# A change to a kernel

A Trainium2 kernel in Tile. Each change is traced through the code before it is run; then its result is given, and at the end why.

## The inputs

From the reference program:

~~~python
kernel_name = 'mk_gnn_resnorm_d1_gnn_r8_bc10ac'
def setup_inputs(seed: int=0):
    np.random.seed(seed)
    _w = jnp.asarray
    def _rec_inputs():
        import jax
        import jax.numpy as jnp
        _gk = jax.random.key(seed)
        x = -0.0008691 + 1 * jax.random.normal(jax.random.fold_in(_gk, 1), (6250, 128), jnp.float32)
        src = jax.random.randint(jax.random.fold_in(_gk, 2), (100000,), 0, 6250, jnp.int32)
        dst = jax.random.randint(jax.random.fold_in(_gk, 3), (100000,), 0, 6250, jnp.int32)
        _o = jnp.argsort(dst, stable=True)
        src = src[_o]
        dst = dst[_o]
        edge_type_2 = jax.random.randint(jax.random.fold_in(_gk, 12), (100000,), 0, 2, jnp.int32)
        return (x, src, dst, edge_type_2)
    x, src, dst, edge_type_2 = _rec_inputs()
    def _L0_gnn_setup():
        import jax, jax.numpy as jnp
        import numpy as np
        IN_DIM = 128
        OUT_DIM = 128
        N_NODES = 1250
        N_EDGES = 80000
        key = jax.random.key(seed)
        ks = jax.random.split(key, 9)
        X = jax.random.normal(ks[0], (N_NODES, IN_DIM), dtype=jnp.float32)
        edge_index = jax.random.randint(ks[1], (2, N_EDGES), 0, N_NODES, dtype=jnp.int64)
        edge_types = jax.random.randint(ks[2], (N_EDGES,), 0, 2, dtype=jnp.int64)
        s = 1.0 / np.sqrt(IN_DIM)
        W_data = jax.random.uniform(ks[3], (OUT_DIM, IN_DIM), minval=-s, maxval=s, dtype=jnp.float32)
        b_data = jax.random.uniform(ks[4], (OUT_DIM,), minval=-s, maxval=s, dtype=jnp.float32)
        W_control = jax.random.uniform(ks[5], (OUT_DIM, IN_DIM), minval=-s, maxval=s, dtype=jnp.float32)
        b_control = jax.random.uniform(ks[6], (OUT_DIM,), minval=-s, maxval=s, dtype=jnp.float32)
        W_self = jax.random.uniform(ks[7], (OUT_DIM, IN_DIM), minval=-s, maxval=s, dtype=jnp.float32)
        b_self = jax.random.uniform(ks[8], (OUT_DIM,), minval=-s, maxval=s, dtype=jnp.float32)
        return {'X': X, 'edge_index': edge_index, 'edge_types': edge_types, 'W_data': W_data, 'b_data': b_data, 'W_control': W_control, 'b_control': b_control, 'W_self': W_self, 'b_self': b_self}
    _L0_gnn_all = _L0_gnn_setup()
    _L0_gnn_in = {k: v for k, v in _L0_gnn_all.items() if k in ('W_data', 'b_data', 'W_control', 'b_control', 'W_self', 'b_self')}
    del _L0_gnn_all
    return {'x': x, 'src': src, 'dst': dst, 'edge_type_2': edge_type_2, 'L0_gnn_W_data': _L0_gnn_in['W_data'], 'L0_gnn_b_data': _L0_gnn_in['b_data'], 'L0_gnn_W_control': _L0_gnn_in['W_control'], 'L0_gnn_b_control': _L0_gnn_in['b_control'], 'L0_gnn_W_self': _L0_gnn_in['W_self'], 'L0_gnn_b_self': _L0_gnn_in['b_self']}
~~~

## The kernel

This version passes the check below. Parts that the changes do not touch are left out, as marked.

~~~python
from contextlib import ExitStack
from math import prod
import concourse.bass as bass
import concourse.tile as tile
from concourse import mybir
from concourse.bass import ds
from concourse.masks import make_identity
from concourse._compat import with_exitstack
F32 = mybir.dt.float32
BF16 = mybir.dt.bfloat16
I32 = mybir.dt.int32
AF = mybir.ActivationFunctionType
ALU = mybir.AluOpType
AX = mybir.AxisListType
SP = mybir.EngineType.SP
ACT = mybir.EngineType.Activation
PSUM = bass.MemoryType.PSUM
DRAM = bass.MemoryType.DRAM
P = 128
D = 128
D3 = 3 * D
N = 6250
E = 100000
NB = 49
NP = NB * P
EPS = 1e-05
BAD = 1e6
WN = 160
KT = 21
WIN = KT * P
GROUPS = [1, 2] + [4] * 8
NW = sum(GROUPS)
R = 32
W4 = WN - P
NT = 2 * NB
NS = 25
LIST = 64
EL = 6
BASE = 128.0
NGB = -(-(N - NW * WN) // P)
GT = [-(-(min(P, N - NW * WN - P * i) * 17) // P) + 1 for i in range(NGB)]
NBD = -(-(NW + NGB) // 16) * 16
RH = 4
RL = E // (125 * RH)
class Buf:
    def __init__(self, plan, pool, shape, dtype, name, bufs=1, room=None):
        self.pool, self.shape, self.dtype, self.name, self.bufs, self.room = (
            pool, shape, dtype, name, bufs, room)
        plan.rings.setdefault(name, []).append(self)
        self.users, self.keys, self.tile = [], {}, None
    @property
    def t(self):
        if self.tile is None:
            if self.room is None:
                self.tile = self.pool.tile(self.shape, self.dtype, name=self.name, bufs=self.bufs)
            else:
                p, *dims = self.shape
                t = self.pool.tile([p, self.room], self.dtype, name=self.name, bufs=self.bufs)
                names = "abcd"[: len(dims)]
                sizes = dict(zip(names, dims))
                self.tile = t[:, : prod(dims)].rearrange(
                    f"p ({' '.join(names)}) -> p {' '.join(names)}", **sizes)
        return self.tile
class Op:
    __slots__ = ("alts", "due", "lat", "deps", "after", "left", "ready", "start", "end", "out",
                 "index", "engine")
    def __init__(self, alts, due, lat):
        self.alts, self.due, self.lat = alts, due, lat
        self.deps, self.after, self.out = [], [], []
class Plan:
    SEM = 0.12
    OTHER = 0.5
    def __init__(self):
        self.ops, self.rings = [], {}
    def add(self, engine, dur, fn, due, r=(), w=(), lat=0.0):
        alts = engine if isinstance(engine, list) else [(engine, dur, fn)]
        op = Op(alts, due, lat)
        op.index = len(self.ops)
        self.ops.append(op)
        deps = set()
        for items, writes in ((r, False), (w, True)):
            for item in items:
                b, key = item if isinstance(item, tuple) else (item, None)
                for k, (ws, rs) in b.keys.items():
                    if key is None or k is None or k == key:
                        deps.update(ws)
                        if writes:
                            deps.update(rs)
                if writes and key is None:
                    b.keys = {}
                ws, rs = b.keys.setdefault(key, ([], []))
                if writes:
                    b.keys[key] = ([op], [])
                else:
                    rs.append(op)
                if not b.users or b.users[-1] is not op:
                    b.users.append(op)
        deps.discard(op)
        op.deps = list(deps)
        return op
    def since(self, op, engine):
        return op.ready + (0.0 if op.alts[0][0] == engine else self.OTHER)
    def run(self):
# ... lines 104 to 123 left out
        def offer(op):
            for e, _, _ in op.alts:
                lists.setdefault(e, []).append(op)
                free.setdefault(e, 0.0)
# ... lines 128 to 132 left out
        while len(order) < n:
# ... lines 134 to 144 left out
            if best is None:
                raise ValueError(self.stuck())
            t0, _, e, op = best
            dur, fn = next((d, f) for a, d, f in op.alts if a == e)
            op.start, op.end, op.engine = t0, t0 + dur, e
            free[e] = op.end
            for a, _, _ in op.alts:
                lists[a].remove(op)
            order.append((t0, len(order), op, fn))
            for o in op.out:
                if op in o.deps:
                    same = op.lat == 0 and all(a == e for a, _, _ in o.alts)
                    o.ready = max(o.ready, op.end + (0.0 if same else op.lat + self.SEM))
                    o.left -= 1
                if op in o.after:
                    o.ready = max(o.ready, op.start)
                    o.left -= 1
                if not o.left:
# ... lines 163 to 169 left out
        done = lambda o: o.left == -1 or hasattr(o, "start")
# ... lines 171 to 181 left out
def split(n, parts):
    return [n // parts + (i < n % parts) for i in range(parts)]
@with_exitstack
def kernel_body(ctx, tc, x, xt, edges, w, bias, out):
    nc = tc.nc
    const = ctx.enter_context(tc.tile_pool(name="const", bufs=1))
    total = const.tile([1, 1], I32, name="total")
    with ExitStack() as main:
        sums_over_windows(main, tc, x, xt, edges, w, bias, out, total)
    matched = nc.values_load(total[0:1, 0:1])
    with tc.If(matched != E), ExitStack() as rest:
        sums_over_all(rest, tc, x, xt, edges, w, bias, out)
def dve(cols, rate=1.04):
    return 0.07 + cols * rate / 1000
def act(cols):
    return 0.055 + cols / 1200
def sums_over_windows(ctx, tc, x, xt, edges, w, bias, out, total):
    nc = tc.nc
    V, A, G, T, S = nc.vector, nc.scalar, nc.gpsimd, nc.tensor, nc.sync
    dram = ctx.enter_context(tc.tile_pool(name="dram", bufs=1, space=DRAM))
    const = ctx.enter_context(tc.tile_pool(name="consts", bufs=1))
    work = ctx.enter_context(tc.tile_pool(name="work", bufs=2))
    ps = ctx.enter_context(tc.tile_pool(name="ps", bufs=1, space=PSUM))
    ctx.enter_context(tc.manual_schedule())
    plan = Plan()
    add = plan.add
    table = dram.tile([NT * P, D3], BF16, name="table")
    packed = dram.tile([len(GROUPS), 2, P, NT], BF16, name="packed")
    def B(pool, shape, dtype, name, bufs=1, room=None):
        return Buf(plan, pool, shape, dtype, name, bufs, room)
    def C(shape, dtype, name):
        return Buf(plan, const, shape, dtype, name, 1)
    T0 = 36.0
    TW = 13.0
    LAT = 0.15
    r0 = C([125, RH, 1], I32, "r0")
    add("SP", 0.1, lambda: S.dma_start(
        r0.t, edges.rearrange("(p h k) c -> p h (k c)", p=125, h=RH)[:, :, 1:2]), -10.0, w=[r0],
        lat=4.0)
    w_sb = C([D, D3], F32, "w_sb")
    b1 = C([1, D3], F32, "b1")
    add("ACT", 0.1, lambda: A.dma_start(w_sb.t, w), 0.0, [], [w_sb], lat=2.5)
    add("ACT", 0.1, lambda: A.dma_start(b1.t, bias), 0.0, [], [b1], lat=2.5)
    iota_f = C([P, P], F32, "iota_f")
    add("POOL", 0.4, lambda: G.iota(iota_f.t, pattern=[[1, P]], base=0, channel_multiplier=0,
                                    allow_small_or_imprecise_dtypes=True), 0.0, w=[iota_f])
    pid = C([P, 1], F32, "pid")
    add("POOL", 0.2, lambda: G.iota(pid.t, pattern=[[0, 1]], base=0, channel_multiplier=1,
                                    allow_small_or_imprecise_dtypes=True), 0.0, w=[pid])
    def vec(due, cols, fn, r, w, rate=1.04):
        return add("DVE", dve(cols, rate), fn, due, r, w)
    bound_f = C([P, NBD], F32, "bound_f")
# ... lines 234 to 253 left out
    iota1_b = C([P, WN], BF16, "iota1_b")
# ... lines 255 to 279 left out
    vec(1.5, P, lambda: V.tensor_scalar_mul(minus.t, ident.t, -1.0), [ident], [minus])
    wbase = C([P, NW], I32, "wbase")
    add("POOL", 0.2, lambda: G.iota(wbase.t, pattern=[[WN, NW]], base=-1, channel_multiplier=0),
        0.3, w=[wbase])
    one3 = C([P, P], BF16, "one3")
    vec(0.3, P, lambda: V.memset(one3.t, 0.0), [], [one3], 0.3)
    for i in range(3):
        vec(0.3, P, lambda i=i: V.memset(one3.t[R * i : R * i + 1, :], 1.0), [], [one3], 0.3)
    counts = C([P, len(GROUPS) + NGB], F32, "counts")
    low = lambda: B(ps, [P, 512], F32, "vt", 1)
    begun = C([125, RH, NBD], F32, "begun")
    r0f = C([125, RH], F32, "r0f")
    vec(0.3, 1, lambda: V.tensor_copy(r0f.t, r0.t[:, :, 0]), [r0], [r0f])
    sh0 = [125, RH, NBD]
    vec(0.3, RH * NBD, lambda: V.tensor_tensor(
        begun.t, bound_f.t[:125, None, :].to_broadcast(sh0), r0f.t[:, :, None].to_broadcast(sh0),
        op=ALU.is_gt), [r0f, bound_f], [begun])
    row_ps = low()
    def count_rows():
        for h in range(RH):
            T.matmul(row_ps.t[:NBD, 0:1], begun.t[:, h, :], ones.t[:125], start=h == 0,
                     stop=h == RH - 1)
# ... lines 302 to 311 left out
        in_offset=bass.IndirectOffsetOnAxis(ap=row_i.t[:, 0:1], axis=0)),
# ... lines 313 to 329 left out
    for a, b, top in tops:
        vec(0.9, b - a, lambda a=a, b=b, top=top: V.tensor_scalar_min(
            first.t[:, a:b], first_ps.t[:1, a:b], float(top)), [first_ps], [(first, a)])
    def load_edges(b, n, out_, due, buf, key, engine):
        def fn():
            eng, typ = (S, SP) if engine == "SP" else (A, ACT)
            if b:
                at = nc.values_load(
                    first.t[0:1, b : b + 1], engines=(typ,), min_val=0, max_val=E - n,
                    skip_runtime_bounds_check_because="it counts edges and is held to E - n")
                src = edges[ds(at, n), :]
            else:
                src = edges[:n, :]
            eng.dma_start(out_(), src.rearrange("(p k) c -> p k c", k=n // P))
        add(engine, 1.0 if b else 0.1, fn, due, [first] if b else [], [(buf, key)], lat=2.0)
    left = C([1, D3], F32, "left")
    mid = C([1, D3], BF16, "mid")
    brows = C([P, D3], BF16, "brows")
    vec(0.2, D3, lambda: V.memset(brows.t, 0.0), [], [brows], 0.3)
    add("ACT", 0.4, lambda: A.copy(brows.t[:1], b1.t), 0.5, [b1], [brows])
    vec(0.5, D3, lambda: V.tensor_sub(left.t, b1.t, brows.t[:1]), [b1, brows], [left])
    add("ACT", 0.4, lambda: A.copy(mid.t, left.t), 0.5, [left], [mid])
    vec(0.5, D3, lambda: V.tensor_sub(brows.t[2 * R : 2 * R + 1], left.t, mid.t), [left, mid],
        [(brows, 2)])
    add("ACT", 0.4, lambda: A.copy(brows.t[R : R + 1], mid.t), 0.6, [mid], [(brows, 1)])
    evict = lambda o, src, cols, due, r, w, lat=0.0: add(
        [("ACT", act(cols), lambda: A.copy(o(), src())),
         ("DVE", dve(cols), lambda: V.tensor_copy(o(), src()))], None, None, due, r, w, lat)
    copy = lambda o, src, cols, due, r, w: add(
        [("ACT", 0.1 + cols / 1000, lambda: A.copy(o(), src())),
         ("DVE", 0.11 + cols * 0.00104, lambda: V.tensor_copy(o(), src()))], None, None, due, r, w)
    m3 = C([P, NT, D3], BF16, "m3")
    tv = table.rearrange("(b p) c -> p b c", p=P)
    table_b = Buf(plan, None, None, None, "table_b")
    packed_b = Buf(plan, None, None, None, "packed_b")
    CH = 4
    XC = 4 * WN
    MS = 1.3
    DQ = 10
    chunks = {}
    m3_key = lambda g: [(m3, (min(g, NS - 1), i)) for i in range(3)]
    for q in range(NS):
        bs = range(2 * q, min(2 * q + 2, NB))
        nb = len(bs)
        c = 2 * q // CH
        due = 4.0 + MS * q
        if c not in chunks:
            n = min(CH, NB - c * CH) * P
            chunks[c] = xa = B(work, [D, n], F32, "xc", 3, XC)
            e = ("ACT", A) if c % 2 else ("SP", S)
            add(e[0], 0.1, lambda xa=xa, c=c, n=n, e=e: e[1].dma_start(
                xa.t, xt[:, c * CH * P : c * CH * P + n]), due - 4, [], [xa], lat=3.0)
        xa = chunks[c]
        mp = B(ps, [P, 512], F32, "g", 3)
        for i, b in enumerate(bs):
            def product(i=i, b=b, c=c, xa=xa, mp=mp, q=q):
                o = mp.t[:, 256 * i : 256 * i + 256]
                at = (b - c * CH) * P
                T.matmul(o, xa.t[:, at : at + P], w_sb.t[:, : 2 * D], start=i == 0, stop=False,
                         skip_group_check=True)
                T.matmul(o, one3.t, brows.t[:, : 2 * D], start=False, stop=q < DQ,
                         skip_group_check=True)
            add("PE", 0.58, product, due, [xa, w_sb, one3, brows], [mp])
        ts = slice(4 * q, 4 * q + 2 * nb)
        n = 2 * nb * D
        pv3 = lambda mp=mp, nb=nb: mp.t[:, : 2 * nb * D].rearrange("p (t f) -> p t f", f=D)
        mv3 = lambda i, ts=ts: m3.t[:, ts, i * D : (i + 1) * D]
        if q < DQ:
# ... lines 398 to 400 left out
            add("DVE", dve(n), lambda pv3=pv3, mv3=mv3, r1=r1: V.tensor_sub(r1.t, pv3(), mv3(0)),
                due + 1.2, [mp, (m3, (q, 0))], [r1])
            add("ACT", act(n), lambda mv3=mv3, r1=r1: A.copy(mv3(1), r1.t), due + 1.8, [r1],
                [(m3, (q, 1))])
            add("DVE", dve(n), lambda mv3=mv3, r1=r1: V.tensor_sub(mv3(2), r1.t, mv3(1)),
                due + 2.4, [r1, (m3, (q, 1))], [(m3, (q, 2))])
        for i in range(3 if q >= DQ else 0):
            d = due + 0.6 + 1.2 * i
            evict(lambda mv3=mv3, i=i: mv3(i), pv3, n, d, [mp], [(m3, (q, i))])
            if i < 2:
                def less_(mp=mp, ts=ts, i=i, nb=nb):
                    for h in range(nb):
                        T.matmul(mp.t[:, 256 * h : 256 * h + 256], minus.t,
                                 m3.t[:, ts.start + 2 * h : ts.start + 2 * h + 2,
                                      i * D : (i + 1) * D],
                                 start=False, stop=i == 1, skip_group_check=True)
                add("PE", 0.11 * nb, less_, d + 0.6, [minus, (m3, (q, i))], [mp])
        e = ("ACT", A) if q % 2 else ("SP", S)
        add(e[0], 0.1, lambda ts=ts, e=e: e[1].dma_start(tv[:, ts, :], m3.t[:, ts, :]), due + 8,
            m3_key(q), [(table_b, q)], lat=3.5)
    def own(o, lhs, n):
        qs = [(j, min(R, n - R * j)) for j in range(-(-n // R))]
        for j, m in qs:
            T.matmul(o(j, m), lhs(j, m), w_sb.t[:, 2 * D :], start=False, stop=False,
                     skip_group_check=True)
        for j, m in qs:
            T.matmul(o(j, m), one3.t[:, :m], brows.t[:, 2 * D :], start=False, stop=False,
                     skip_group_check=True)
    def close(tag, n0, step, rows, sums_a, block, due):
        nw = len(sums_a)
        nb = nw + bool(block)
        m0 = rows
        xr = B(work, [P, nb, D], F32, "xr" + tag, 2, (5 if tag == "" else 1) * D)
        h = xr
        pick = lambda ap: ap[n0 : n0 + nw * step, :].rearrange("(b p) f -> p b f", p=step)[:m0]
        late = m3_key(6)
        add("SP", 0.1, lambda: S.dma_start(xr.t[:m0, :nw, :], pick(x)), due - 20, late,
            [(xr, ("x", k)) for k in range(nw)], lat=2.5)
        mb = R * len(block)
        if block:
            xb = B(work, [D, len(block), W4], F32, "xb", 2, 4 * W4)
            for j, (at, _) in enumerate(block):
                add("SP", 0.1, lambda at=at, j=j: S.dma_start(
                    xr.t[R * j : R * j + R, nw, :], x[at : at + R, :]), due - 20, late,
                    [(xr, ("x", nw + j))], lat=2.5)
                add("SP", 0.1, lambda at=at, j=j: S.dma_start(
                    xb.t[:, j, :], xt[:, at : at + R]), due - 20, late, [(xb, j)], lat=2.5)
            f = low()
            def mms():
                o = lambda j, m: f.t[R * j : R * j + R, :D]
                for j, (_, bs) in enumerate(block):
                    T.matmul(o(j, R), fold.t, bs.t, start=True, stop=False, skip_group_check=True)
                own(o, lambda j, m: xb.t[:, j, :], mb)
            add("PE", 0.6, mms, due, [xb, w_sb, one3, brows, fold] + [b for _, b in block], [f])
        mv = B(work, [P, nb, 2], F32, "mv" + tag, 2, 10)
        for k in range(nb):
            if k < nw:
                a, da = sums_a[k]
                m = m0
                s = B(work, [P, D], F32, "s", 3)
                add("ACT", act(D), lambda a=a, s=s, m=m: A.copy(s.t[:m], a.t[:m, 0:D]), da, [a],
                    [s])
                for c in (1, 2):
                    vec(da, D, lambda a=a, s=s, c=c, m=m: V.tensor_add(
                        s.t[:m], s.t[:m], a.t[:m, c * D : (c + 1) * D]), [a, s], [s])
                keys = [("x", k)]
                got, src = s, lambda s=s, m=m: s.t[:m]
            else:
                da, m = due + 1, mb
                keys = [("x", nw + j) for j in range(len(block))]
                got, src = f, lambda f=f, m=m: f.t[:m, :D]
            vec(da, D, lambda src=src, k=k, m=m: V.scalar_tensor_tensor(
                h.t[:m, k, :], src(), 0.0, xr.t[:m, k, :], op0=ALU.max, op1=ALU.add),
                [got] + [(xr, key) for key in keys], [(h, ("a", k))] + [(h, key) for key in keys])
            st = B(work, [P, 6], F32, "st", 4)
            add("DVE", 0.2, lambda k=k, st=st, m=m: V.bn_stats(st.t[:m], h.t[:m, k, :]), da + 1,
                [(h, ("a", k))], [st])
            add("DVE", 0.1, lambda k=k, st=st, m=m: V.bn_aggr(mv.t[:m, k, :], st.t[:m]), da + 1,
                [st], [(mv, k)])
        v, s0, rr, q, rstd, nm = (B(work, [P, nb], F32, k + tag, 2, 5)
                                  for k in ("v", "s0", "rr", "q", "rstd", "nm"))
        due2 = due + 2
        parts = [(slice(0, nb), m0)] if not block or mb == m0 else [
            (slice(0, nw), m0), (slice(nw, nb), mb)]
        for c, m in parts:
            small = lambda fn, r, w, e="DVE", d=.07: add(e, d, fn, due2, r, w)
            key = c.start
            small(lambda c=c, m=m: V.tensor_scalar_add(v.t[:m, c], mv.t[:m, c, 1], EPS), [mv],
# ... lines 489 to 515 left out
        for j, (at, _) in enumerate(block):
# ... lines 517 to 519 left out
    def ranks(gi, w0, nw, when, step, engines):
# ... lines 521 to 529 left out
        fl = lambda b: b.t.rearrange("p k w d -> p (k w) d")
        f2 = lambda b: b.t.rearrange("p k w -> p (k w)")[:, :, None].to_broadcast([P, n, 2])
        F = lambda name, dt=F32: B(work, [P, KT, nw], dt, name, 1, rm)
        F2 = lambda name: B(work, [P, KT, nw, 2], BF16, name, 1, 2 * rm)
        rel, lows, inside, far, u, pay = (F(k) for k in ("rel", "low", "inside", "far", "u", "pay"))
        cb, lo = F("cb", I32), F("lo", I32)
# ... lines 536 to 570 left out
        for ci in range(4):
            hot, k0, k1 = hots[ci], ks[ci], ks[ci + 1]
            for k in range(k0, k1):
                due = when + 2 + step * k
                vec(due - (2.0 if k else 0.5), nw * NT, lambda k=k, hot=hot, k0=k0: V.tensor_tensor(
# ... lines 576 to 579 left out
                    [st1, iota1_b], [(hot, k)], 0.52)
                def mm(wt, k, start, stop, hot=hot, k0=k0):
                    m = hot.t[:, k - k0].rearrange("p w c -> p (w c)")
                    for j in range(4):
                        T.matmul(acc.t[R * j : R * j + R, : nw * NT], wt.t[:, R * j : R * j + R],
                                 m, start=start, stop=stop, skip_group_check=True)
# ... lines 586 to 607 left out
            for i, f in enumerate((lo1, to1)):
# ... lines 609 to 611 left out
                vec(dc, m * R, lambda tf=tf: tf(V), [hr, f], [(two, i)], 0.52)
            def scatter(k0=k0, k1=k1, two=two, hot=hot):
                for k in range(k0, k1):
                    for i in range(nw):
                        q = 64 * (i % 2)
                        T.matmul(vv()[q : q + 64, i // 2, :],
                                 two.t[:, (k - k0) * nw + i].rearrange("p f r -> p (f r)"),
                                 hot.t[:, k - k0, i, :], start=k == 0 and i < 2, stop=k == KT - 1,
                                 skip_group_check=True)
# ... lines 621 to 625 left out
        def take():
            if both:
                A.copy(vs.t[:, :both], vv()[:, :both])
            if both < nh:
                A.copy(vs.t[:64, both], vv()[:64, both])
        add("ACT", act(nh * NT), take, d2 + 1, [vt], [vs])
        def put():
            if both:
                S.dma_start(packed[gi, :both].rearrange("h p c -> p h c"), vs.t[:, :both])
            if both < nh:
                S.dma_start(packed[gi, both, :64], vs.t[:64, both])
        add("SP", 0.1, put, d2 + 1, [vs], [(packed_b, gi)], lat=2.0)
        to_d = B(work, [P, nw, NS, 2], BF16, "to_d", 2, 4 * NS * 2)
        for t in range(4):
            nx = NS if t < 2 else NS - 1
            for par in range(min(2, nw)):
                pn = (nw + 1 - par) // 2
                copy(lambda t=t, par=par, nx=nx: to_d.t[R * t : R * t + R, par : nw : 2, :nx, :],
                     lambda t=t, par=par, nx=nx, pn=pn:
                     vs.t[par * 64 + R : par * 64 + 2 * R, :pn, t : NT : 4][:, :, :, None]
                     .to_broadcast([R, pn, nx, 2]), pn * nx * 2, d2 + 2, [vs],
                     [(to_d, ("m", t, par))])
        pv = B(work, [P, nw, KT], F32, "pv", 1, rm)
        d3 = d2 + 3
        vec(d3, n, lambda: V.scalar_tensor_tensor(
            pv.t, slot.t.rearrange("p k w -> p w k"), BASE + R - 0.5,
            pay.t.rearrange("p k w -> p w k"), op0=ALU.is_ge, op1=ALU.mult), [slot, pay], [pv])
        m8 = B(work, [P, nw, 8], F32, "m8", 1, 32)
        for i in range(nw):
            vec(d3, KT, lambda i=i: V.max(m8.t[:, i, :], pv.t[:, i, :]), [pv], [(m8, i)])
        fl8 = B(work, [P, nw, 8], F32, "fl8", 1, 32)
        n8 = B(work, [P, nw], F32, "n8", 1, 4)
# ... lines 658 to 663 left out
        def prefix():
            for j in range(4):
                T.matmul(sp_ps.t[R * j : R * j + R, 0:nw], ltri.t[:, R * j : R * j + R], n8b.t,
                         start=True, stop=True, skip_group_check=True)
# ... lines 668 to 671 left out
        s4 = [P, nw, EL, 2]
# ... lines 673 to 691 left out
        def listed():
            for i in range(nw):
                q = 64 * (i % 2)
                o = 8 + 4 * (i // 2)
                for e in range(EL):
                    T.matmul(sp_ps.t[q : q + 64, o : o + 3], hl.t[:, i * EL + e, :],
                             f4.t[:, i, e, :], start=e == 0, stop=e == EL - 1,
                             skip_group_check=True)
        add("PE", 0.03 * nw * EL, listed, d3, [hl, f4], [sp_ps])
        ls = B(work, [P, nh, 3], F32, "ls", 1, 6)
        at = B(work, [P, nh], I32, "at", 1, 2)
# ... lines 703 to 709 left out
        for par in range(min(2, nw)):
# ... lines 711 to 748 left out
        return to_d, gls
    def sums(gi, w0, nw, placed):
        to_d, gls = placed
        xc = B(work, [D, nw * WN], F32, "xc", 3, XC)
# ... lines 753 to 755 left out
        for i in range(nw):
# ... lines 757 to 766 left out
                add("DVE", dve(half * NT, 0.26), lambda sp=sp, rs=rs: V.tensor_scalar(
                    sp.t[:, rs], sp.t[:, rs], pid1.t, None, op0=ALU.is_equal), due - 4 + q,
                    [sp, pid1], [sp])
# ... lines 770 to 779 left out
            for g in range(NS):
# ... lines 781 to 783 left out
                def stage1(g=g, gp=gp, sp=sp, last=last):
                    for t in range(2 if last else 4):
                        T.matmul(gp.t[R * t : R * t + R, :D3], sp.t[:, :, 4 * g + t],
                                 m3.t[:, 4 * g + t, :], start=True, stop=True)
# ... lines 788 to 796 left out
                def stage2(g=g, gs=gs, a=a, hot2=hot2, last=last):
                    for j in range(4):
                        T.matmul(a.t[R * j : R * j + R, :D3], hot2.t[:, g, R * j : R * j + R],
                                 gs.t, start=g == 0, stop=False, skip_group_check=True)
                    for c in range(3):
                        T.matmul(a.t[R * c : R * c + R, D3:], hot2.t[:, g, P:],
                                 gs.t[:, c * D : (c + 1) * D], start=False, stop=last,
                                 skip_group_check=True)
                add("PE", 0.22, stage2, d + 0.9, [gs, (hot2, g // 5)], [a])
                if g == 12:
                    def own_a(i=i, a=a, xc=xc):
                        own(lambda j, m: a.t[R * j : R * j + R, :D],
                            lambda j, m: xc.t[:, i * WN + R * j : i * WN + R * j + R], P)
                    add("PE", 0.3, own_a, d + 1, [xc, w_sb, one3, brows], [a])
            bs = B(work, [3 * R, D], F32, "bs", 5)
            evict(lambda bs=bs: bs.t, lambda a=a: a.t[: 3 * R, D3:], D, due + TW + 0.8, [a], [bs])
            got.append((w0 + i, a, due + TW + 0.8, bs))
        return got
    def gathered(bi, when, step):
        nt, n0 = GT[bi], NW * WN + bi * P
        nn = min(P, N - n0)
        gi = len(GROUPS) + bi
        top = max(GT)
        G2 = lambda name, dt=F32: B(work, [P, nt], dt, "t_" + name, 2, top)
        raw = B(work, [P, nt, 3], I32, "t_raw", 2, 3 * top)
        load_edges(NW + bi, nt * P, lambda: raw.t, when - 12, raw, None, "SP")
        rel, lows, ins, far, code = (G2(k) for k in ("rel", "lows", "ins", "far", "code"))
        cb, idx = G2("cb", I32), G2("idx", I32)
        d = when - 6
        vec(d, nt, lambda: V.tensor_scalar_add(rel.t, raw.t[:, :, 1], 1.0 - n0), [raw], [rel])
        vec(d, nt, lambda: V.tensor_single_scalar(lows.t, rel.t, nn + 0.5, op=ALU.is_lt), [rel],
            [lows])
        vec(d, nt, lambda: V.scalar_tensor_tensor(
            ins.t, rel.t, 0.5, lows.t, op0=ALU.is_ge, op1=ALU.mult,
            accum_out=counts.t[:, gi : gi + 1]), [rel, lows], [ins, (counts, gi)])
        vec(d, nt, lambda: V.tensor_single_scalar(cb.t, raw.t[:, :, 0], 7,
                                                  op=ALU.arith_shift_right), [raw], [cb])
        vec(d, nt, lambda: V.tensor_single_scalar(far.t, raw.t[:, :, 2], 0.0, op=ALU.not_equal),
            [raw], [far])
        vec(d, nt, lambda: V.tensor_add(far.t, far.t, cb.t), [far, cb], [far])
        vec(d, nt, lambda: V.scalar_tensor_tensor(
            idx.t, far.t, 128.0, raw.t[:, :, 0], op0=ALU.mult, op1=ALU.add), [far, raw], [idx])
        vec(d, nt, lambda: V.tensor_mul(code.t, rel.t, ins.t), [rel, ins], [code])
        xc = B(work, [D, P], F32, "t_xc", 2)
        add("SP", 0.1, lambda: S.dma_start(xc.t[:, :nn], xt[:, n0 : n0 + nn]), when, m3_key(6), [xc],
            lat=2.5)
        ga = B(ps, [P, 512], F32, "ga", 1)
        for k in range(nt):
            at = when + step * k
            m = B(work, [P, D3], BF16, "t_msg", 8)
            add("POOL", 1.25, lambda m=m, k=k: G.indirect_dma_start(
                out=m.t, out_offset=None, in_=table[:, :],
                in_offset=bass.IndirectOffsetOnAxis(ap=idx.t[:, k : k + 1], axis=0)),
                at, [idx, table_b], [m], lat=2.0)
            hot = B(work, [P, P], BF16, "t_hot", 4)
            vec(at + 2, P, lambda hot=hot, k=k: V.tensor_scalar(
                hot.t, iota1_b.t[:, :P], code.t[:, k : k + 1], None, op0=ALU.is_equal),
                [code, (iota1_b, 0)], [hot], 0.26)
            def mm(m=m, hot=hot, k=k):
                for j in range(-(-nn // R)):
                    T.matmul(ga.t[R * j : R * j + R, :D3], hot.t[:, R * j : R * j + R], m.t,
                             start=k == 0, stop=False, skip_group_check=True)
            add("PE", 0.165, mm, at + 4.5, [hot, m], [ga])
        end = when + step * nt + 6
        add("PE", 0.3, lambda: own(lambda j, m: ga.t[R * j : R * j + m, :D],
                                   lambda j, m: xc.t[:, R * j : R * j + m], nn), end,
            [xc, w_sb, one3, brows], [ga])
        close("g", n0, nn, nn, [(ga, end)], [], end + 2)
    w0 = 0
    todo = []
    for gi, nw in enumerate(GROUPS):
        if gi == 0:
            when, step, engines = 3.0, 0.9, ["SP"]
        elif gi == 1:
            when, step, engines = 18.0, 1.1, ["SP", "ACT"]
        else:
            when, step, engines = T0 + w0 * TW - 58, 1.8, ["SP"]
            if gi == 2:
                when, step = 36.0, 1.3
        todo.append((gi, w0, nw, when, step, engines))
        w0 += nw
    placed = [ranks(*a) for a in todo]
    held = []
    for gi, w0, nw, *_ in todo:
        got = sums(gi, w0, nw, placed[gi])
        held += [(i * WN + P, bs) for i, _, _, bs in got]
        block, held = (held, []) if gi else ([], held)
        close("", w0 * WN, WN, P, [(a, d) for _, a, d, _ in got], block,
              T0 + (w0 + nw) * TW + 2)
    total_tiles = sum(GT)
    g0, g1 = T0 + 2 * TW, T0 + (NW - 2) * TW
    done = 0
    for bi, nt in enumerate(GT):
        gathered(bi, g0 + (g1 - g0) * done / total_tiles, (g1 - g0) / max(total_tiles, 20))
        done += nt
    total_ps = low()
    nt = len(GROUPS) + NGB
    add("PE", 0.1, lambda: T.matmul(total_ps.t[:1, :nt], ones.t, counts.t, start=True, stop=True),
        1e4, [ones, counts], [total_ps])
    total_f = C([1, 1], F32, "total_f")
    vec(1e4, nt, lambda: V.tensor_reduce(total_f.t, total_ps.t[:1, :nt], axis=AX.X, op=ALU.add),
        [total_ps], [total_f])
    vec(1e4, 1, lambda: V.tensor_copy(total, total_f.t), [total_f], [])
    plan.run()
def sums_over_all(ctx, tc, x, xt, edges, w, bias, out):
    nc = tc.nc
    dram = ctx.enter_context(tc.tile_pool(name="dram_all", bufs=1, space=DRAM))
    const = ctx.enter_context(tc.tile_pool(name="const_all", bufs=1))
    work = ctx.enter_context(tc.tile_pool(name="work_all", bufs=2))
    ps = ctx.enter_context(tc.tile_pool(name="ps_all", bufs=1, space=PSUM))
    EC = 125
    rows = dram.tile([2 * NP, D], F32, name="rows_all")
    own = dram.tile([NP, D], F32, name="own_all")
    sums = dram.tile([N + P, D], F32, name="sums")
    w_sb = const.tile([D, D3], F32, name="w_all")
    nc.sync.dma_start(w_sb, w)
    b_sb = const.tile([1, D3], F32, name="b_all")
    nc.sync.dma_start(b_sb, bias)
    one = const.tile([1, P], F32, name="one_all")
    nc.vector.memset(one, 1.0)
    for b in range(NB):
        xs = work.tile([D, P], F32, name="xs_all")
        nc.sync.dma_start(xs, xt[:, b * P : (b + 1) * P])
        y = ps.tile([P, D3], F32, name="y_all")
        nc.tensor.matmul(y, xs, w_sb, start=True, stop=False)
        nc.tensor.matmul(y, one, b_sb, start=False, stop=True)
        ys = work.tile([P, D3], F32, name="ys_all")
# ... lines 924 to 928 left out
    ident = const.tile([P, P], F32, name="ident_all")
    make_identity(nc, ident)
    earlier = const.tile([P, P], F32, name="earlier")
    nc.vector.memset(earlier, 1.0)
    nc.gpsimd.affine_select(earlier, earlier, pattern=[[-1, P]], compare_op=ALU.is_gt,
                            fill=0.0, base=0, channel_multiplier=1)
    spare = const.tile([P, 1], F32, name="spare")
    nc.gpsimd.iota(spare, pattern=[[0, 1]], base=N, channel_multiplier=1,
                   allow_small_or_imprecise_dtypes=True)
    zero = const.tile([P, D], F32, name="zero")
    nc.vector.memset(zero, 0.0)
    for n0 in range(0, N + P, P):
        n = min(P, N + P - n0)
        nc.sync.dma_start(sums[n0 : n0 + n, :], zero[:n])
    with tc.For_i(0, E, EC) as i:
        e = work.tile([EC, 3], I32, name="e")
        nc.sync.dma_start(e, edges[ds(i, EC), :])
        far = work.tile([EC, 1], I32, name="far_all")
        nc.vector.tensor_scalar(far, e[:, 2:3], 0.0, float(NP), op0=ALU.not_equal, op1=ALU.mult)
        idx1 = work.tile([EC, 1], I32, name="idx1")
        nc.vector.tensor_add(idx1, far, e[:, 0:1])
        m = work.tile([EC, D], F32, name="m")
# ... lines 951 to 954 left out
        to = work.tile([EC, 1], F32, name="to")
        nc.vector.tensor_copy(to, e[:, 1:2])
        to_ps = ps.tile([EC, EC], F32, name="to_ps")
        nc.tensor.transpose(to_ps, to.to_broadcast([EC, EC]), ident[:EC, :EC])
        same = work.tile([EC, EC], F32, name="same")
        nc.vector.tensor_single_scalar(same, to_ps, to, op=ALU.is_equal)
        again = work.tile([EC, EC], F32, name="again")
        n_again = work.tile([EC, 1], F32, name="n_again")
        nc.vector.scalar_tensor_tensor(again, same, 1.0, earlier[:EC, :EC], op0=ALU.mult,
                                       op1=ALU.mult, accum_out=n_again)
        away = work.tile([EC, 1], F32, name="away")
        nc.vector.tensor_sub(away, spare[:EC], to)
        nc.vector.scalar_tensor_tensor(away, n_again, 0.0, away, op0=ALU.is_gt, op1=ALU.mult)
        dest = work.tile([EC, 1], I32, name="dest")
        nc.vector.tensor_add(dest, away, to)
        sum_ps = ps.tile([EC, D], F32, name="sum_ps")
        nc.tensor.matmul(sum_ps, same, m, start=True, stop=True)
        sm = work.tile([EC, D], F32, name="sm")
# ... lines 973 to 977 left out
    for b in range(NB):
# ... lines 979 to 981 left out
        for name, src in (("s_in", sums), ("o_in", own), ("x_in", x)):
            t = work.tile([P, D], F32, name=name)
            nc.sync.dma_start(t[:n], src[bs, :])
            parts.append(t)
        h = work.tile([P, D], F32, name="h_all")
        nc.vector.tensor_add(h[:n], parts[0][:n], parts[1][:n])
        nc.vector.scalar_tensor_tensor(h[:n], h[:n], 0.0, parts[2][:n], op0=ALU.max, op1=ALU.add)
        st = work.tile([P, 6], F32, name="st_all")
        nc.vector.bn_stats(st[:n], h[:n])
        mv = work.tile([P, 2], F32, name="mv_all")
        nc.vector.bn_aggr(mv[:n], st[:n])
        v = work.tile([P, 4], F32, name="v_all")
# ... lines 994 to 1003 left out
def kernel(x, src, dst, edge_type_2, L0_gnn_W_data, L0_gnn_b_data, L0_gnn_W_control,
# ... lines 1005 to 1021 left out
    args = [
        nc.dram_tensor(name, a.shape, mybir.dt.from_np(a.dtype), kind="ExternalInput").ap()
        for name, a in arrays.items()
    ]
    args.append(nc.dram_tensor("out_0", (N, D), F32, kind="ExternalOutput").ap())
# ... lines 1027 to 1031 left out
~~~

## The check

Each version is built for the chip and then run in the instruction-level simulator with its race detector on. The run must end, and the outputs must be finite and agree with the reference within bounds. A version can fail by a data race, a semaphore race, a deadlock, NaN or inf, wrong values, a read of memory that it has not written, or a refusal by the build. The simulator fills memory that was never written with NaN and refuses most reads of bytes that still belong to an earlier tile. Tile gives a tile its slot at its first write; tiles of one tag take their slots in the order in which the code first writes them, while other ready work may be reordered; a deadlock over slots is found when the kernel is built. The race detector takes semaphore waits and drains, with what follows from them, as order. Queue order serves between TensorE's matmuls and transposes, except in the row-tile case below; on another engine it does not order a compute instruction's write after an earlier compute instruction's read, whatever the distance. It also counts as data races, when nothing orders them, two engines on one PSUM bank and 32-partition quadrant, reads included; two matmuls from different row tiles of one tiling mode into one bank and quadrant; and two Pool instructions in which different Q7 cores both read or both write the same 16 partitions, the cores being counted from each operand's start partition. A wait on an engine's compute instruction covers its earlier compute instructions. Most reads of SBUF or PSUM bytes last written under another tensor's name are refused, padding included.

## Change 1, to the kernel above

~~~diff
--- before.py
+++ after.py
@@ -28,7 +28,7 @@
 WN = 160
 KT = 21
 WIN = KT * P
-GROUPS = [1, 2] + [4] * 8
+GROUPS = [1, 2] + [4] * 6
 NW = sum(GROUPS)
 R = 32
 W4 = WN - P
@@ -39,6 +39,7 @@
 BASE = 128.0
 NGB = -(-(N - NW * WN) // P)
 GT = [-(-(min(P, N - NW * WN - P * i) * 17) // P) + 1 for i in range(NGB)]
+GB = 4
 NBD = -(-(NW + NGB) // 16) * 16
 RH = 4
 RL = E // (125 * RH)
@@ -68,7 +69,7 @@
         self.alts, self.due, self.lat = alts, due, lat
         self.deps, self.after, self.out = [], [], []
 class Plan:
-    SEM = 0.12
+    HOP = {"PE": 0.22, "ACT": 0.15, "DVE": 0.11, "POOL": 0.12, "SP": 0.12}
     OTHER = 0.5
     def __init__(self):
         self.ops, self.rings = [], {}
@@ -154,7 +155,7 @@
             for o in op.out:
                 if op in o.deps:
                     same = op.lat == 0 and all(a == e for a, _, _ in o.alts)
-                    o.ready = max(o.ready, op.end + (0.0 if same else op.lat + self.SEM))
+                    o.ready = max(o.ready, op.end + (0.0 if same else op.lat + self.HOP[e]))
                     o.left -= 1
                 if op in o.after:
                     o.ready = max(o.ready, op.start)
@@ -213,7 +214,7 @@
         return Buf(plan, const, shape, dtype, name, 1)
     T0 = 36.0
     TW = 13.0
-    LAT = 0.15
+    LAT = 0.1
     r0 = C([125, RH, 1], I32, "r0")
     add("SP", 0.1, lambda: S.dma_start(
         r0.t, edges.rearrange("(p h k) c -> p h (k c)", p=125, h=RH)[:, :, 1:2]), -10.0, w=[r0],
@@ -358,6 +359,8 @@
     copy = lambda o, src, cols, due, r, w: add(
         [("ACT", 0.1 + cols / 1000, lambda: A.copy(o(), src())),
          ("DVE", 0.11 + cols * 0.00104, lambda: V.tensor_copy(o(), src()))], None, None, due, r, w)
+    acopy = lambda o, src, cols, due, r, w: add(
+        "ACT", 0.1 + cols / 1000, lambda: A.copy(o(), src()), due, r, w)
     m3 = C([P, NT, D3], BF16, "m3")
     tv = table.rearrange("(b p) c -> p b c", p=P)
     table_b = Buf(plan, None, None, None, "table_b")
@@ -376,11 +379,11 @@
         if c not in chunks:
             n = min(CH, NB - c * CH) * P
             chunks[c] = xa = B(work, [D, n], F32, "xc", 3, XC)
-            e = ("ACT", A) if c % 2 else ("SP", S)
+            e = ("ACT", A) if c == 1 else ("SP", S)
             add(e[0], 0.1, lambda xa=xa, c=c, n=n, e=e: e[1].dma_start(
-                xa.t, xt[:, c * CH * P : c * CH * P + n]), due - 4, [], [xa], lat=3.0)
+                xa.t, xt[:, c * CH * P : c * CH * P + n]), due - 5, [], [xa], lat=3.0)
         xa = chunks[c]
-        mp = B(ps, [P, 512], F32, "g", 3)
+        mp = B(ps, [P, 512], F32, *(("a", 2) if q % 5 > 2 else ("g", 3)))
         for i, b in enumerate(bs):
             def product(i=i, b=b, c=c, xa=xa, mp=mp, q=q):
                 o = mp.t[:, 256 * i : 256 * i + 256]
@@ -415,9 +418,11 @@
                                       i * D : (i + 1) * D],
                                  start=False, stop=i == 1, skip_group_check=True)
                 add("PE", 0.11 * nb, less_, d + 0.6, [minus, (m3, (q, i))], [mp])
-        e = ("ACT", A) if q % 2 else ("SP", S)
-        add(e[0], 0.1, lambda ts=ts, e=e: e[1].dma_start(tv[:, ts, :], m3.t[:, ts, :]), due + 8,
-            m3_key(q), [(table_b, q)], lat=3.5)
+        if q % 2 or q == NS - 1:
+            t0 = 4 * (q - q % 2)
+            add("SP", 0.1, lambda t0=t0, t1=ts.stop: S.dma_start(
+                tv[:, t0:t1, :], m3.t[:, t0:t1, :]), due + 8, m3_key(q) + m3_key(q - q % 2),
+                [(table_b, q)], lat=4.5)
     def own(o, lhs, n):
         qs = [(j, min(R, n - R * j)) for j in range(-(-n // R))]
         for j, m in qs:
@@ -439,12 +444,14 @@
         mb = R * len(block)
         if block:
             xb = B(work, [D, len(block), W4], F32, "xb", 2, 4 * W4)
+            b0, b1_ = block[0][0] - P, block[-1][0] + R
             for j, (at, _) in enumerate(block):
                 add("SP", 0.1, lambda at=at, j=j: S.dma_start(
                     xr.t[R * j : R * j + R, nw, :], x[at : at + R, :]), due - 20, late,
                     [(xr, ("x", nw + j))], lat=2.5)
-                add("SP", 0.1, lambda at=at, j=j: S.dma_start(
-                    xb.t[:, j, :], xt[:, at : at + R]), due - 20, late, [(xb, j)], lat=2.5)
+            add("SP", 0.1, lambda: S.dma_start(
+                xb.t, xt[:, b0:b1_].rearrange("d (b p) -> d b p", p=WN)[:, :, P:]), due - 20, late,
+                [xb], lat=2.5)
             f = low()
             def mms():
                 o = lambda j, m: f.t[R * j : R * j + R, :D]
@@ -458,22 +465,20 @@
                 a, da = sums_a[k]
                 m = m0
                 s = B(work, [P, D], F32, "s", 3)
-                add("ACT", act(D), lambda a=a, s=s, m=m: A.copy(s.t[:m], a.t[:m, 0:D]), da, [a],
-                    [s])
-                for c in (1, 2):
-                    vec(da, D, lambda a=a, s=s, c=c, m=m: V.tensor_add(
-                        s.t[:m], s.t[:m], a.t[:m, c * D : (c + 1) * D]), [a, s], [s])
+                vec(da, D3 + 70, lambda a=a, s=s, m=m: V.tensor_reduce(
+                    s.t[:m], a.t[:m, :D3].rearrange("p (c d) -> p d c", c=3), axis=AX.X,
+                    op=ALU.add), [a], [s])
                 keys = [("x", k)]
                 got, src = s, lambda s=s, m=m: s.t[:m]
             else:
                 da, m = due + 1, mb
                 keys = [("x", nw + j) for j in range(len(block))]
                 got, src = f, lambda f=f, m=m: f.t[:m, :D]
-            vec(da, D, lambda src=src, k=k, m=m: V.scalar_tensor_tensor(
+            vec(da, D + 70, lambda src=src, k=k, m=m: V.scalar_tensor_tensor(
                 h.t[:m, k, :], src(), 0.0, xr.t[:m, k, :], op0=ALU.max, op1=ALU.add),
                 [got] + [(xr, key) for key in keys], [(h, ("a", k))] + [(h, key) for key in keys])
             st = B(work, [P, 6], F32, "st", 4)
-            add("DVE", 0.2, lambda k=k, st=st, m=m: V.bn_stats(st.t[:m], h.t[:m, k, :]), da + 1,
+            add("DVE", 0.28, lambda k=k, st=st, m=m: V.bn_stats(st.t[:m], h.t[:m, k, :]), da + 1,
                 [(h, ("a", k))], [st])
             add("DVE", 0.1, lambda k=k, st=st, m=m: V.bn_aggr(mv.t[:m, k, :], st.t[:m]), da + 1,
                 [st], [(mv, k)])
@@ -640,7 +645,7 @@
             nx = NS if t < 2 else NS - 1
             for par in range(min(2, nw)):
                 pn = (nw + 1 - par) // 2
-                copy(lambda t=t, par=par, nx=nx: to_d.t[R * t : R * t + R, par : nw : 2, :nx, :],
+                acopy(lambda t=t, par=par, nx=nx: to_d.t[R * t : R * t + R, par : nw : 2, :nx, :],
                      lambda t=t, par=par, nx=nx, pn=pn:
                      vs.t[par * 64 + R : par * 64 + 2 * R, :pn, t : NT : 4][:, :, :, None]
                      .to_broadcast([R, pn, nx, 2]), pn * nx * 2, d2 + 2, [vs],
@@ -812,56 +817,78 @@
             evict(lambda bs=bs: bs.t, lambda a=a: a.t[: 3 * R, D3:], D, due + TW + 0.8, [a], [bs])
             got.append((w0 + i, a, due + TW + 0.8, bs))
         return got
-    def gathered(bi, when, step):
-        nt, n0 = GT[bi], NW * WN + bi * P
-        nn = min(P, N - n0)
-        gi = len(GROUPS) + bi
-        top = max(GT)
-        G2 = lambda name, dt=F32: B(work, [P, nt], dt, "t_" + name, 2, top)
-        raw = B(work, [P, nt, 3], I32, "t_raw", 2, 3 * top)
-        load_edges(NW + bi, nt * P, lambda: raw.t, when - 12, raw, None, "SP")
-        rel, lows, ins, far, code = (G2(k) for k in ("rel", "lows", "ins", "far", "code"))
-        cb, idx = G2("cb", I32), G2("idx", I32)
-        d = when - 6
-        vec(d, nt, lambda: V.tensor_scalar_add(rel.t, raw.t[:, :, 1], 1.0 - n0), [raw], [rel])
-        vec(d, nt, lambda: V.tensor_single_scalar(lows.t, rel.t, nn + 0.5, op=ALU.is_lt), [rel],
+    gbase = C([P, NGB], I32, "gbase")
+    add("POOL", 0.2, lambda: G.iota(gbase.t, pattern=[[P, NGB]], base=NW * WN - 1,
+                                    channel_multiplier=0), 3, w=[gbase])
+    def gathered(bis, when, step):
+        nt, k_ = GT[bis[0]], len(bis)
+        n = nt * k_
+        gi = len(GROUPS) + bis[0]
+        top = GB * max(GT)
+        raw = B(work, [P, k_, nt, 3], I32, "t_raw", 2, 3 * top)
+        for j, bi in enumerate(bis):
+            load_edges(NW + bi, nt * P, lambda j=j: raw.t[:, j], when - 14 + 0.1 * j, raw, j, "SP")
+        G2 = lambda name, dt=F32: B(work, [P, k_, nt], dt, "t_" + name, 1, top)
+        rel, lows, ins, far = (G2(k) for k in ("rel", "lows", "ins", "far"))
+        cb, idx = G2("cb", I32), B(work, [P, n], I32, "t_idx", 2, top)
+        code = B(work, [P, n, 2], BF16, "t_code", 2, 2 * top)
+        d = when - 8
+        nn = min(P, N - NW * WN - P * bis[0])
+        fl = lambda b: b.t.rearrange("p b k -> p (b k)")
+        f2 = lambda b: fl(b)[:, :, None].to_broadcast([P, n, 2])
+        vec(d, n, lambda: V.tensor_sub(
+            rel.t, raw.t[:, :, :, 1], gbase.t[:, bis[0] : bis[0] + k_, None].to_broadcast(
+                [P, k_, nt])), [raw, gbase], [rel])
+        vec(d, n, lambda: V.tensor_single_scalar(lows.t, rel.t, nn + 0.5, op=ALU.is_lt), [rel],
             [lows])
-        vec(d, nt, lambda: V.scalar_tensor_tensor(
+        vec(d, n, lambda: V.scalar_tensor_tensor(
             ins.t, rel.t, 0.5, lows.t, op0=ALU.is_ge, op1=ALU.mult,
             accum_out=counts.t[:, gi : gi + 1]), [rel, lows], [ins, (counts, gi)])
-        vec(d, nt, lambda: V.tensor_single_scalar(cb.t, raw.t[:, :, 0], 7,
-                                                  op=ALU.arith_shift_right), [raw], [cb])
-        vec(d, nt, lambda: V.tensor_single_scalar(far.t, raw.t[:, :, 2], 0.0, op=ALU.not_equal),
-            [raw], [far])
-        vec(d, nt, lambda: V.tensor_add(far.t, far.t, cb.t), [far, cb], [far])
-        vec(d, nt, lambda: V.scalar_tensor_tensor(
-            idx.t, far.t, 128.0, raw.t[:, :, 0], op0=ALU.mult, op1=ALU.add), [far, raw], [idx])
-        vec(d, nt, lambda: V.tensor_mul(code.t, rel.t, ins.t), [rel, ins], [code])
-        xc = B(work, [D, P], F32, "t_xc", 2)
-        add("SP", 0.1, lambda: S.dma_start(xc.t[:, :nn], xt[:, n0 : n0 + nn]), when, m3_key(6), [xc],
-            lat=2.5)
-        ga = B(ps, [P, 512], F32, "ga", 1)
-        for k in range(nt):
-            at = when + step * k
-            m = B(work, [P, D3], BF16, "t_msg", 8)
-            add("POOL", 1.25, lambda m=m, k=k: G.indirect_dma_start(
-                out=m.t, out_offset=None, in_=table[:, :],
-                in_offset=bass.IndirectOffsetOnAxis(ap=idx.t[:, k : k + 1], axis=0)),
-                at, [idx, table_b], [m], lat=2.0)
-            hot = B(work, [P, P], BF16, "t_hot", 4)
-            vec(at + 2, P, lambda hot=hot, k=k: V.tensor_scalar(
-                hot.t, iota1_b.t[:, :P], code.t[:, k : k + 1], None, op0=ALU.is_equal),
-                [code, (iota1_b, 0)], [hot], 0.26)
-            def mm(m=m, hot=hot, k=k):
-                for j in range(-(-nn // R)):
-                    T.matmul(ga.t[R * j : R * j + R, :D3], hot.t[:, R * j : R * j + R], m.t,
-                             start=k == 0, stop=False, skip_group_check=True)
-            add("PE", 0.165, mm, at + 4.5, [hot, m], [ga])
-        end = when + step * nt + 6
-        add("PE", 0.3, lambda: own(lambda j, m: ga.t[R * j : R * j + m, :D],
-                                   lambda j, m: xc.t[:, R * j : R * j + m], nn), end,
-            [xc, w_sb, one3, brows], [ga])
-        close("g", n0, nn, nn, [(ga, end)], [], end + 2)
+        vec(d, n, lambda: V.tensor_single_scalar(cb.t, raw.t[:, :, :, 0], 7,
+                                                 op=ALU.arith_shift_right), [raw], [cb])
+        vec(d, n, lambda: V.tensor_single_scalar(far.t, raw.t[:, :, :, 2], 0.0,
+                                                 op=ALU.not_equal), [raw], [far])
+        vec(d, n, lambda: V.tensor_add(far.t, far.t, cb.t), [far, cb], [far])
+        vec(d, n, lambda: V.scalar_tensor_tensor(
+            idx.t.rearrange("p (b k) -> p b k", k=nt), far.t, 128.0, raw.t[:, :, :, 0],
+            op0=ALU.mult, op1=ALU.add), [far, raw], [idx])
+        vec(d, 2 * n, lambda: V.tensor_tensor(code.t, f2(rel), f2(ins), op=ALU.mult), [rel, ins],
+            [code])
+        KB = 6
+        for j, bi in enumerate(bis):
+            n0 = NW * WN + bi * P
+            xc = B(work, [D, P], F32, "t_xc", 2)
+            start = when + step * nt * j
+            add("SP", 0.1, lambda xc=xc, n0=n0: S.dma_start(xc.t[:, :nn], xt[:, n0 : n0 + nn]),
+                start, m3_key(6), [xc], lat=2.5)
+            ga = B(ps, [P, 512], F32, "ga", 1)
+            for k in range(nt):
+                at = start + step * k
+                kk = j * nt + k
+                if k % KB == 0:
+                    kn = min(KB, nt - k)
+                    hot = B(work, [P, kn, P], BF16, "t_hot", 2, KB * P)
+                    s4 = [P, kn, P // 2, 2]
+                    vec(at + 1, kn * P, lambda hot=hot, kk=kk, kn=kn, s4=s4: V.tensor_tensor(
+                        hot.t.rearrange("p k (c d) -> p k c d", d=2),
+                        iota1_b.t[:, :P].rearrange("p (c d) -> p c d", d=2)[:, None]
+                        .to_broadcast(s4), code.t[:, kk : kk + kn, None, :].to_broadcast(s4),
+                        op=ALU.is_equal), [code, (iota1_b, 0)], [hot], 0.52)
+                m = B(work, [P, D3], BF16, "t_msg", 6)
+                add("POOL", 1.25, lambda m=m, kk=kk: G.indirect_dma_start(
+                    out=m.t, out_offset=None, in_=table[:, :],
+                    in_offset=bass.IndirectOffsetOnAxis(ap=idx.t[:, kk : kk + 1], axis=0)),
+                    at, [idx, table_b], [m], lat=2.0)
+                def mm(m=m, hot=hot, k=k, ga=ga):
+                    for i in range(-(-nn // R)):
+                        T.matmul(ga.t[R * i : R * i + R, :D3], hot.t[:, k % KB, R * i : R * i + R],
+                                 m.t, start=k == 0, stop=False, skip_group_check=True)
+                add("PE", 0.165, mm, at + 4.5, [hot, m], [ga])
+            end = start + step * nt + 6
+            add("PE", 0.3, lambda ga=ga, xc=xc: own(
+                lambda i, m: ga.t[R * i : R * i + m, :D],
+                lambda i, m: xc.t[:, R * i : R * i + m], nn), end, [xc, w_sb, one3, brows], [ga])
+            close("g", n0, nn, nn, [(ga, end)], [], end + 2)
     w0 = 0
     todo = []
     for gi, nw in enumerate(GROUPS):
@@ -883,12 +910,15 @@
         block, held = (held, []) if gi else ([], held)
         close("", w0 * WN, WN, P, [(a, d) for _, a, d, _ in got], block,
               T0 + (w0 + nw) * TW + 2)
-    total_tiles = sum(GT)
     g0, g1 = T0 + 2 * TW, T0 + (NW - 2) * TW
+    step = max((g1 - g0) / max(sum(GT), 20), 1.3)
     done = 0
-    for bi, nt in enumerate(GT):
-        gathered(bi, g0 + (g1 - g0) * done / total_tiles, (g1 - g0) / max(total_tiles, 20))
-        done += nt
+    full = len(GT) - (GT[-1] != GT[0])
+    for b0 in range(0, NGB, GB):
+        for bis in (range(b0, min(b0 + GB, full)), range(max(b0, full), min(b0 + GB, NGB))):
+            if len(bis):
+                gathered(list(bis), g0 + step * done, step)
+                done += sum(GT[bi] for bi in bis)
     total_ps = low()
     nt = len(GROUPS) + NGB
     add("PE", 0.1, lambda: T.matmul(total_ps.t[:1, :nt], ones.t, counts.t, start=True, stop=True),
~~~

### Trace

1. The hunks, in order.
- `GROUPS` goes from eight fours to six. This moves `NW`, `NGB` and `GT`. `GB = 4` is new.
- `SEM` becomes `HOP[e]`, and `LAT` drops. Both are planner timings.
- `acopy` is an ACT-only copy, used for the `to_d` writes.
- The `xc` loads move between queues. `mp` uses PSUM tag `a` (2) when `q % 5 > 2`, else `g` (3).
- Table stores now cover pairs of `q`, all on SP.
- `xb` is loaded by one DMA instead of one per `j`.
- In `close`, an ACT copy and two adds become one `tensor_reduce` from PSUM into `s`.
- `gathered` takes a list of blocks. It has a new `gbase`, wider `t_idx` and `t_code`, a batched `t_hot`, and one `counts` column per list.
- The calling loop groups the blocks by four.

2. Constants. `NW` = 1 + 2 + 24 = 27 and `NW * WN` = 4320, leaving 1930 nodes. `NGB` = 16, since 15 blocks hold 1920 and the last holds 10. `GT` is 18 for i = 0..14 (2176/128 = 17, plus 1) and 3 for i = 15 (170 gives 2, plus 1). `NBD` = ceil(43/16)·16 = 48; the old value was also 48 (35 + 6 = 41). `counts` is `[P, 8 + 16]`, so 24 columns.

3. `HOP[e]`: every engine name added in the printed lines is one of PE, ACT, DVE, POOL or SP, all of them keys. A remaining use of `SEM` in the omitted part of `run` cannot be seen and is not assumed.

4. Table stores: does each of the 98 tiles get stored? At q = 1, `t0` = 0 and `ts.stop` = 8. At q = 13, `t0` = 48 and the stop is 56. At q = 23 the range is 88..96. At q = 24 the second clause holds, `t0` = 96 and the stop is 98. The read keys are `m3_key(q) + m3_key(q - q % 2)`, both halves. The gather still reads `table_b` with key None, which collects every store. Coverage and order hold.

5. `mp` on tag `a`: the first trips are q = 0, 1, 2 on `g`, 3 and 4 on `a`, 5 on `g`. The tile is `[P, 512]` F32, one 2 KiB bank. The product's first matmul starts with `i == 0`; the second block's columns 256.. are written with `start=False`, after the clear, so they overwrite and then add. Could an `a` slot be reused while still read? `evict` and the first subtraction list `mp` among their reads, and tiles of a tag follow ring order. The allocation of `a` inside `sums` is left out, so its count there is not judged. The printed accesses raise nothing.

6. `xb`: for gi = 1, `block` holds windows 0, 1, 2, so `b0` = 128 − 128 = 0 and `b1_` = 448 + 32 = 480 = 3·160. The slice `[:, :, P:]` gives `[128, 3, 32]`, the shape of `xb`. For the last group, windows 23..26, the range is 3680..4320, four windows. The whole buffer is one key and `mms` reads `xb` whole. That hunk closes.

7. `tensor_reduce`: the view `p (c d) -> p d c` of `a.t[:m, :D3]` gives `[128, 128, 3]`, reduced along X into `s` `[128, 128]`. There is one PSUM input on VectorE with an SBUF output, and the Trainium skill's PSUM page allows that engine to read PSUM. `a` and `s` are declared to the planner. The sum is the same three parts.

8. `acopy` writes `to_d` from `vs`, both in SBUF, with the same slices and keys as before; only the engine choice is narrowed.

9. `gathered`, shapes. The loop gives lists [0..3], [4..7], [8..11], [12..14] and [15], because `full` = 16 − 1 = 15. For the first, `k_` = 4, nt = 18, n = 72, `raw` `[128, 4, 18, 3]` in room 216. `gbase` column i is 4319 + 128·i, so `rel` = dst − n0 + 1, as the old `1.0 - n0` gave. `nn` is 128 for full lists and 10 for the last. `code` is bf16 holding 0..128 in range, exact. Values outside are multiplied by `ins` = 0.

10. `hot`: kk = j·18 + k, with a new tile at k = 0, 6, 12. The slice `kk : kk + 6` stays inside the block, since 18 = 3·6. For the last list, kn = 3. The matmul reads `hot.t[:, k % KB, ...]` of the current tile, bound by default argument. `idx.t[:, kk : kk + 1]` runs to 71. Closures bind `ga`, `xc`, `m` and `hot`. On space: scratch grows by about 2.5 KB, `t_hot` by 2 KB, and `t_msg` shrinks by 1.5 KB, about 3.0 KB per partition net. The total cannot be formed.

11. `counts`: who writes each column? In the new code `gi = len(GROUPS) + bis[0]` and `accum_out=counts.t[:, gi : gi + 1]` is issued once per list. The list starts are 0, 4, 8, 12, 15, so columns 8, 12, 16, 20 and 23 are written. Columns 0..7 belong to the eight window groups, whose writing lines in `ranks` are left out.

12. Who writes columns 9, 10, 11, 13, 14, 15, 17, 18, 19, 21 and 22? The old `gathered(bi, ...)` ran once per block with `gi = len(GROUPS) + bi`, filling each one. The new one gives the sum over four blocks a single column. The lines after `counts = C([P, len(GROUPS) + NGB], F32, "counts")` go on to `low` and `begun`, with no memset beside it, and the diff adds none. The earlier version had a writer for every gathered column, so none of its printed lines needed a clear. A clear in an omitted line is possible but not supported by anything shown.

13. Who reads them? `nt = len(GROUPS) + NGB` is 24, and `T.matmul(total_ps.t[:1, :nt], ones.t, counts.t, ...)` streams all of `counts.t`, 24 columns. Then `tensor_reduce` sums `total_ps.t[:1, :nt]`. Eleven columns were never written under the name `counts`. `counts` is a single-buffer tile of pool `consts`, so no ring wait or earlier user fills them. The planner's dependency on `counts` waits only for recorded writers and cannot supply missing bytes. The simulator's fill there is NaN.

14. Weighing. Steps 4 to 10 leave no failing printed access. Step 13 occurs on every schedule, near the end (due 1e4). Its root is a read of memory never written. The forecast is a refusal at the `total_ps` matmul reading the unwritten `counts` columns, with NaN on the way as the nearest alternative label. The remaining doubt is an unseen memset of `counts`.

Verdict before the run: it reads memory that it has not written, or goes out of bounds (chance of passing: 12 in 100).

### Result

The version read memory that it had not written, or went out of bounds.

~~~text
RuntimeError: Attempt to read data for sbuf tensor counts_131 (id: 34) accessed memory that's partially uninitialized
~~~

## Trying a fix

Step 13 found this fault. The tensor in the message, counts_131, is `counts`, 24 columns wide. The matmul into `total_ps` reads all 24, but change 1 leaves columns 9-11, 13-15, 17-19, 21 and 22 without a writer. They must hold zero, so one early memset of the whole tile suffices.

~~~diff
--- before.py
+++ after.py
@@ -288,4 +288,5 @@
         vec(0.3, P, lambda i=i: V.memset(one3.t[R * i : R * i + 1, :], 1.0), [], [one3], 0.3)
     counts = C([P, len(GROUPS) + NGB], F32, "counts")
+    vec(0.3, len(GROUPS) + NGB, lambda: V.memset(counts.t, 0.0), [], [counts])
     low = lambda: B(ps, [P, 512], F32, "vt", 1)
     begun = C([125, RH, NBD], F32, "begun")
~~~

The memset writes every column under key None, so each later writer that the plan records for `counts`, such as `(counts, gi)`, depends on it and comes after it. The eleven spare columns add zero and the five list sums stay whole. No tile or space is added. What remains is a slightly shifted planner order and a race or value fault that the refusal may have hidden, since it came at a read due near the end. Chance of passing: 87 in 100.

The patched version passed the check.

The run confirms that eleven cleared columns complete the read and that the early memset raises no race; the patched version was not run on a chip. The patch cures the fault: zero is the true count of a column whose edges are summed in its list's column. It costs one VectorE instruction and gives up no part of the change. Numbering the columns by list and narrowing `counts` and the final `nt` would serve too.

## Why change 1 failed

The deciding rule is the checker's, as the message states it: bytes must be written before they are read. Before the change, `gathered` ran once per block with its own `gi`, so each gathered column had a writer and needed no clear.

By the code, a chip would add leftover SBUF bytes into `total`, so `tc.If(matched != E)` would turn on garbage. Most likely it takes `sums_over_all`, and the guard means nothing (not run).

The trace in hindsight. Steps 11 to 13 decided it. The recounts agree: `NW` = 27, `NGB` = 16, `GT` 18 and 3, `NBD` = 48, scratch growth of 2528 + 2048 − 1536 = 3040 bytes. Step 11 leaves columns 0..7 to omitted lines of `ranks`, and step 12 allows for an unseen memset; the result settles that no earlier clear covered the whole buffer. Step 3 left a remaining use of `SEM` open; the run got past planning, and the patched version, which passed, keeps that hunk. No second fault showed.

To carry over. When a change merges several accumulator writes into one column, recount which columns of the buffer still have a writer and compare them with the span that the final reduction reads.
